# A change to a kernel

A Trainium2 kernel in raw Bass. Each change is traced through the code before it is run; then its result is given, and at the end why.

## The inputs

The reference program's inputs, by name, type and shape:

~~~text
x: float32 [8, 112, 512]
ctx_2048: float32 [8, 375, 512]
L0_xattn_q_w: float32 [512, 512]
L0_xattn_q_b: float32 [512]
L0_xattn_k_w: float32 [512, 512]
L0_xattn_k_b: float32 [512]
L0_xattn_v_w: float32 [512, 512]
L0_xattn_v_b: float32 [512]
L0_xattn_k_img_w: float32 [512, 512]
L0_xattn_k_img_b: float32 [512]
L0_xattn_v_img_w: float32 [512, 512]
L0_xattn_v_img_b: float32 [512]
L0_xattn_o_w: float32 [512, 512]
L0_xattn_o_b: float32 [512]
L0_xattn_norm_q_w: float32 [512]
L0_xattn_norm_k_w: float32 [512]
L0_xattn_norm_k_img_w: float32 [512]
L0_ffn_W1: float32 [8, 512, 1024]
L0_ffn_b1: float32 [8, 1024]
L0_ffn_W2: float32 [8, 1024, 1024]
L0_ffn_b2: float32 [8, 1024]
L0_ffn_W3: float32 [8, 1024, 512]
L0_ffn_b3: float32 [8, 512]
L0_ffn_Wg: float32 [512, 8]
L0_ffn_bg: float32 [8]
~~~

## The kernel

This version passes the check below. Parts that the changes do not touch are left out, as marked.

~~~python
from contextlib import ExitStack
import concourse.bass as bass
from concourse import mybir
F32 = mybir.dt.float32
F32R = mybir.dt.float32r
U32 = mybir.dt.uint32
I32 = mybir.dt.int32
ALU = mybir.AluOpType
ACT = mybir.ActivationFunctionType
AX = mybir.AxisListType
P = 128
B, L, D = 8, 112, 512
NC = D // P
NH, HD = 16, 32
IMG, KEYS = 257, 375
TXT = KEYS - IMG
IMGE = IMG + 1
KT = 3
TAIL = KEYS - 2 * P
KP = KEYS + 1
TOK = L + KEYS
E, H = 8, 1024
T = B * L
BLOCK = 256
# ... lines 25 to 29 left out
V_QB, V_KB, V_KIB, V_VB, V_VIB, V_NQ, V_NK, V_NKI = range(8)
# ... lines 31 to 43 left out
LAG = 2
FIRST, LAST, DONE = 0, B - 1, B
# ... lines 46 to 62 stand in the diff
    with ExitStack() as ctx:
        def sb(name, shape, dt=F32):
            return ctx.enter_context(nc.sbuf_tensor(name, shape, dt))
        def psum(name, shape):
            return ctx.enter_context(nc.psum_tensor(name, shape, F32))
        def sem(name):
            return ctx.enter_context(nc.semaphore(name))
        slots_d = nc.dram_tensor("slots_d", ((MAX_BLOCKS + 1) * BLOCK, D), F32).ap()
        xn2_d = nc.dram_tensor("xn2_d", (B, L, D), F32).ap()
        x1_d = nc.dram_tensor("x1_d", (B, L, D), F32).ap()
        vlast_d = nc.dram_tensor("vlast_d", (B, D), F32).ap()
# ... lines 74 to 80 stand in the diff
        a2 = sb("a2", [P, 2, NC, L], F32R)
        ident, ones = sb("ident", [P, P]), sb("ones", [P, P])
        upper, iota = sb("upper", [P, P]), sb("iota", [P, P])
        vec = sb("vec", [P, 8, NC])
        vbias, nq = sb("vbias", [P, NC]), sb("nq", [P, NC])
        obr = sb("obr", [P, D])
        wgs, bgr = sb("wgs", [P, NC, E]), sb("bgr", [P, E])
        b12s = sb("b12s", [P, E, 16])
        pidx, lneps, mhalf = sb("pidx", [P, 1]), sb("lneps", [P, 1]), sb("mhalf", [P, 4])
# ... lines 90 to 96 stand in the diff
        off = [0]
        def part(n):
            off[0] += n
            return scr[:, off[0] - n:off[0]]
        kn, vn = [None, None], [None, None]
        for i in (1, 0):
            even_at = off[0]
            kn[i] = part(NC * KP).rearrange("p (c k) -> p c k", c=NC)
            vn[i] = part(KT * D).rearrange("p (t d) -> p t d", t=KT)
        cr = part(NC * KEYS).rearrange("p (c k) -> p c k", c=NC)
        sq = part(NC * TOK).rearrange("p (c k) -> p c k", c=NC)
# ... lines 108 to 118 stand in the diff
        assert off[0] <= 14304
        lg = scr[:, 14304:14368].rearrange("p (b e) -> p b e", b=B)
        xt = xr[:, 0:NC * L].rearrange("p (c q) -> p c q", c=NC)
# ... lines 122 to 125 left out
        halves = c2[:, :].rearrange("p (i n) -> p i n", i=2)
        cH, cL = ((halves[:, i, 0:NC * IMGE].rearrange("p (c k) -> p c k", c=NC),
# ... lines 128 to 136 left out
        multiples, count = scr[:, 1200:1200 + FULL], scr[:, 1208:1208 + E]
        nblk, ends, base = scr[:, 840:848], scr[:, 848:856], scr[:, 856:864]
        slotf = scr[:, 864:880].rearrange("p (c b) -> p c b", c=2)
        cmpb = scr[:, 896:896 + 16 * E].rearrange("p (j e) -> p j e", e=E)
        ebf = scr[:, 1024:1040]
# ... lines 142 to 148 stand in the diff
        back = scr[:, off[0]:off[0] + 6 * D].rearrange("p (b d) -> p b d", b=6)
        rows_n = [back[:, i, :] for i in range(6)] + [xb, x1]
# ... lines 151 to 159 left out
        xTL = c2[:, 1024:2048].rearrange("p (c n) -> p c n", c=NC)
        b3s = xn
# ... lines 162 to 210 stand in the diff
            for i, m in enumerate(ORDER):
                if i >= 2:
                    sp.wait_ge(S["wh_done"], i - 1)
                    sp.wait_ge(S["wl_done"], i - 1)
                sp.dma_start(raw_w[i % 2], wT[m]).then_inc(wraw_in[i % 2], 16)
                if i == 0:
                    sp.dma_start(cr, ctxT[0]).then_inc(S["c_in"], 16)
                if i == 1:
# ... lines 219 to 231 stand in the diff
                    for r in range(0, ROWS, B):
                        n = min(B, ROWS - r)
                        sp.dma_start(by_partition[:, r:r + n, :], xr[:, :].unsqueeze(1).to_broadcast([P, n, D])).then_inc(S["zero_stored"], 16)
# ... lines 235 to 243 stand in the diff
                    sp.wait_ge(S["k_done"], NC * B)
                    for pc in range(3):
# ... lines 246 to 252 stand in the diff
                        sp.dma_start(back[0:L], xn2_d[0:6].rearrange("b l d -> l b d")).then_inc(S["rows_in"], 16)
# ... lines 254 to 275 stand in the diff
                    sp.wait_ge(S["eh_done"], pc - 3)
# ... lines 277 to 296 left out
                    sp.sem_inc(S["held"], 1)
            for slot in range(3):
                sp.wait_ge(raw_in[slot], 16 * 2 * (used + 1))
                sp.sem_inc(S["held"], 1)
# ... lines 301 to 303 left out
                sp.sem_inc(S["held"], 1)
            sp.sem_inc(S["experts_over"], 1)
# ... lines 306 to 311 left out
            sp.sem_inc(S["held"], 1)
            sp.wait_ge(S["b3_in"], 16 * (used + 1))
            sp.sem_inc(S["held"], 1)
            sp.wait_ge(S["out_done"], 16 * B)
        @block.gpsimd
        def _(pool):
# ... lines 318 to 327 left out
            pool.wait_ge(S["consts"], 1)
            def rstd(b_count, mv, ve, rs, tag):
                pool.wait_ge(S[tag + "_mv"], b_count)
# ... lines 331 to 371 stand in the diff
            for c in range(2):
# ... lines 373 to 383 left out
        def _(act):
# ... lines 385 to 393 left out
            def stage(name, b, p):
# ... lines 395 to 410 left out
                if name in ("qt", "kt"):
                    rows = L if name == "qt" else TXT
                    act.wait_ge(tile_ready[bank], cnt + 1)
                    act.activation(xn[0:rows, :], tiles[0:rows, bank, :], ACT.Copy).then_inc(tile_free[bank], 1)
                if name in ("k0", "k1", "k2", "k3"):
                    act.wait_ge(tile_ready[bank], cnt + 1)
                    c = int(name[1])
# ... lines 418 to 452 stand in the diff
            def body(b, p):
                for h in range(NH):
                    if h == 9 and has_tail(b):
                        act.wait_ge(S["gate_in"], b)
                        act.activation(xt, pvb[:, 0:NC * L].rearrange("p (c q) -> p c q", c=NC), ACT.Copy).then_inc(S["xt_done"], 1)
                    if h == 14 and has_prep(b):
                        split_queries(b + 1, 1 - p)
# ... lines 460 to 476 stand in the diff
                        split_ctx(act, b + 2, 0)
# ... lines 478 to 483 stand in the diff
                        for pc in range(3):
                            convert(0, pc)
                    if fixed(b, -1) and h == 15:
# ... lines 487 to 493 stand in the diff
                act.wait_ge(S["xT_ready"], j + 1)
                act.activation(xTH, xTb[:, :, :].rearrange("p b (c n) -> p (b c) n", n=BLOCK), ACT.Copy).then_inc(S["xTh_done"], 1)
            act.sem_inc(S["gel_done"], 4)
# ... lines 497 to 518 left out
                            split_input(j + 1)
# ... lines 520 to 531 stand in the diff
            dve.tensor_scalar(nq[:, :], vec[:, V_NQ, :], float(HD) ** -0.5, None, ALU.mult).then_inc(S["nq_done"], 1)
# ... lines 533 to 539 stand in the diff
                dve.sem_inc(S["aggr"], 1)
# ... lines 541 to 546 left out
                dve.tensor_tensor(wL(ORDER[i]), raw_w[i % 2], wH(ORDER[i]).bitcast(F32), ALU.subtract).then_inc(S["wl_done"], 1)
# ... lines 548 to 550 left out
            dve.wait_ge(S["x_in"], 16)
            ln_stats(1, xb, st1, mv1, "ln1")
            split_weights(1)
# ... lines 554 to 563 stand in the diff
                bank, cnt = tile_use(name, b)
                tile = tiles[:, bank, :]
                if name in ("v0", "v1", "v2", "qt", "kt", "k0", "k1", "k2", "k3"):
                    return
                if name == "o":
                    dve.wait_ge(tile_ready[bank], cnt + 1)
                    dve.wait_ge(S["xr_ob"], b)
# ... lines 571 to 583 stand in the diff
                    dve.tensor_tensor(xs2[:, 1, :, :], tile[:, 0:NC * L].rearrange("p (c q) -> p c q", c=NC),
                                      xs2[:, 0, :, :].bitcast(F32), ALU.subtract).then_inc(tile_free[bank], 1)
# ... lines 586 to 595 left out
            def split_keys_low(b, p, c):
                dve.wait_ge(S["kh_done"], NC * b + c + 1)
                dve.tensor_tensor(kL[:, c % 2, :], kn[p][:, c, :], kH[:, c % 2, :].bitcast(F32), ALU.subtract).then_inc(S["kl_done"], 1)
# ... lines 599 to 620 stand in the diff
            def body(b, p):
                for h in range(NH):
# ... lines 623 to 627 left out
                    if h == 12 and has_prep(b):
                        dve.wait_ge(S["squares"], (NC + 2) * (b + 2))
# ... lines 630 to 659 stand in the diff
                        ln_stats(b + 2, xb, st1, mv1, "ln1")
                    if h == 3 and has_prep(b) and not fixed(b, -1):
# ... lines 662 to 672 left out
                        dve.tensor_tensor(sq[:, 0, :], sq[:, 0, :], sq[:, 2, :], ALU.add).then_inc(S["sum_a"], 1)
# ... lines 674 to 676 left out
                    if h == 15 and has_tail(b) and not fixed(b, DONE):
                        dve.wait_ge(S["rows_stored"], 16 * b)
                    if fixed(b, DONE) and h in (2, 3, 8):
# ... lines 680 to 690 stand in the diff
                ins.then_inc(S["route"], 1)
                dve.wait_ge(S["route"], steps[0])
# ... lines 693 to 707 left out
            for b in range(B):
                last = dve.max_index(topi[0:L, b, :], top[0:L, b, :], gw[0:L, b, :])
# ... lines 710 to 713 left out
            number = bc(iota[0:L, 0:E].unsqueeze(1), full)
            dve.tensor_tensor(sel1[0:L], bc(tif[0:L, :, 0:1], full), number, ALU.is_equal)
# ... lines 716 to 722 stand in the diff
            after(dve.tensor_tensor(upto, notbelow, bc(nblk.unsqueeze(1), [P, E, E]), ALU.mult))
            after(dve.tensor_reduce(ends, upto, AX.X, ALU.add))
# ... lines 725 to 772 left out
        def _(pe):
            def three(out, wh, wl, xh, xl, start, stop):
                pe.matmul(out, wh, xh, start=start, stop=False)
                pe.matmul(out, wh, xl, start=False, stop=False)
                return pe.matmul(out, wl, xh, start=False, stop=stop)
            def stage(name, lo, hi, b, p):
# ... lines 779 to 814 left out
                elif name[0] == "v":
# ... lines 816 to 818 left out
                    for c in range(lo, hi):
# ... lines 820 to 822 left out
                        mm = pe.matmul(tile[0:rows, :], cl, wh[:, c, :], start=False, stop=(c == NC - 1))
                elif name == "ms":
                    pe.wait_ge(S["sum_b"], n + 1)
# ... lines 826 to 879 stand in the diff
                    elif has_heads(b):
# ... lines 881 to 885 left out
                    for name, lo, hi in FILL[h]:
                        if has(name, b):
                            if fixed(b, FIRST) and (name, lo) == ("v2", 0):
                                pe.wait_ge(S["wl_done"], 5)
                            if fixed(b, -1) and lo == 0 and name in ("qt", "kt", "v0"):
                                pe.wait_ge(S["wl_done"], 2 + ("qt", "kt", "v0").index(name))
# ... lines 892 to 904 stand in the diff
                    if h == 0 and fixed(b, FIRST):
                        pe.wait_ge(S["small_in"], 64)
                    if h == 5 and fixed(b, FIRST):
                        pe.wait_ge(S["wl_done"], 6)
                if fixed(b, -1):
                    pe.wait_ge(S["xll"], 1)
                    wh, wl = wv(WVI)
                    for c in range(NC):
                        pe.matmul(pvb[0:B, :], xl2[:, 0, c, :], wh[:, c, :], start=(c == 0), stop=False)
                        pe.matmul(pvb[0:B, :], xl2[:, 0, c, :], wl[:, c, :], start=False, stop=False)
# ... lines 915 to 928 stand in the diff
                pe.wait_ge(S["xTl_done"], j)
                for c in range(NC):
                    for t in range(2):
                        mm = pe.transpose(xTb[:, c // 2, (c % 2) * BLOCK + t * P:(c % 2) * BLOCK + (t + 1) * P],
# ... lines 933 to 1010 left out
~~~

## The check

Each version is built for the chip and then run in the instruction-level simulator with its race detector on. The run must end, and the outputs must be finite and agree with the reference within bounds. A version can fail by a data race, a semaphore race, a deadlock, NaN or inf, wrong values, a read of memory that it has not written, or a refusal by the build. The simulator fills memory that was never written with NaN and refuses most reads of bytes that still belong to an earlier tile.

## Change 1, to the kernel above

~~~diff
--- before.py
+++ after.py
@@ -46,17 +46,17 @@
 def tile_use(name, b):
     i = SLOT[name]
     before_o = i - (i > SLOT["o"])
-    if isinstance(b, int) and b < FIRST:
+    if b < FIRST:
         g = before_o - 1
-    elif isinstance(b, int) and b == FIRST:
+    elif b == FIRST:
         g = len(SLOT) - 2 + before_o
-    elif isinstance(b, int) and b >= LAST:
+    elif b >= LAST:
         g = 15 * LAST + 12 + {"v2": 0, "o": b - LAST + 1}[name]
     else:
-        return i % 3, 5 * b + 4 + i // 3
-    return g % 3, g // 3
+        g = 15 * b + 12 + i
+    return g % 2, g // 2
 FULL = -(-T // BLOCK)
-PARTS = (slice(0, IMGE), slice(2 * P, KEYS))
+PARTS = (slice(0, IMGE), slice(IMG, KEYS))
 ROWS = (MAX_BLOCKS + 1) * BLOCK // P
 ZERO_STORES = -(-ROWS // B)
 def cross_attention_moe(nc, x, ctxT, ctx_last, wT, vecs, o_b, wg, bg, experts, b12, b3, out):
@@ -74,7 +74,7 @@
         w2 = sb("w2", [P, 12 * PIECE], F32R)
         c2 = sb("c2", [P, 2 * NC * (IMGE + TAIL)], F32R)
         scr = sb("scr", [P, 14368])
-        kq = sb("kq", [P, 4 * KP + 2 * NC * L + 4 * 4 * L], F32R)
+        kq = sb("kq", [P, 4 * KP + 2 * NC * L], F32R)
         xb, xn, xr, x1 = sb("xb", [P, D]), sb("xn", [P, D]), sb("xr", [P, D]), sb("x1", [P, D])
         xs2 = sb("xs2", [P, 2, NC, L], F32R)
         qn = sb("qn", [P, 2, NC, L])
@@ -90,7 +90,11 @@
         st1, mv1, ve1, rs1 = sb("st1", [P, 6]), sb("mv1", [P, 2]), sb("ve1", [P, 1]), sb("rs1", [P, 1])
         st2, mv2, ve2, rs2 = sb("st2", [P, 6]), sb("mv2", [P, 2]), sb("ve2", [P, 1]), sb("rs2", [P, 1])
         msb, rr = sb("msb", [P, 4]), sb("rr", [P, 4])
-        nmax, sums, rsum = sb("nmax", [P, 4, 2]), sb("sums", [P, 4, 2]), sb("rsum", [P, 4, 2])
+        nmax, sums = sb("nmax", [P, 2, 4, 2]), sb("sums", [P, 2, 2, 4])
+        vx = sb("vx", [P, 2, D])
+        rx = sb("rx", [P, 2, 4, HD])
+        rbc, pvn, af = sb("rbc", [P, 2 * L]), sb("pvn", [P, 2 * L]), sb("af", [P, L])
+        rms = sb("rms", [P, TOK])
         xlT = sb("xlT", [P, NC, B])
         xl2 = sb("xl2", [P, 2, NC, B], F32R)
         vlast = x1[0:B, :]
@@ -108,11 +112,8 @@
         kH = kq[:, 0:2 * KP].rearrange("p (c k) -> p c k", c=2)
         kL = kq[:, 2 * KP:4 * KP].rearrange("p (c k) -> p c k", c=2)
         qH, qL = (kq[:, 4 * KP + i * NC * L:4 * KP + (i + 1) * NC * L].rearrange("p (c q) -> p c q", c=NC) for i in range(2))
-        qz_at = 4 * KP + 2 * NC * L
-        qzH, qzL = (kq[:, qz_at + i * 8 * L:qz_at + (i + 1) * 8 * L].rearrange("p (c j q) -> p c j q", c=2, j=4) for i in range(2))
         sqf = sq.rearrange("p c k -> p (c k)")
         ssum = sqf[:, 0:512]
-        diag = sqf[:, 2 * TOK:2 * TOK + 512]
         probs_at = off[0]
         probs = part(4 * KT * P).rearrange("p (s k) -> p s k", s=4)
         probT = part(8 * KT * L).rearrange("p (s t q) -> p s t q", s=8, t=KT)
@@ -142,7 +143,6 @@
         topi = sb("topi", [P, B, E], U32)
         slotu = sb("slotu", [P, 2, B], U32)
         topw = sb("topw", [P, 2, B])
-        rows_of = sb("rows_of", [P, 4])
         ebi = sb("ebi", [1, 16], I32)
         off[0] = even_at
         raw = [part(PIECE) for _ in range(4)]
@@ -162,49 +162,46 @@
         rows_y = [scr[:, even_at + i * D:even_at + (i + 1) * D] for i in range(12)] + [xs[:, 0, :], xs[:, 1, :]] + [
             gel[:, 2 * i:2 * i + 2, :].rearrange("p s n -> p (s n)") for i in range(2)]
         rows_x = [scr[:, i * D:(i + 1) * D] for i in range(5)] + [ys[:, 0, :], ys[:, 1, :], xb]
-        tiles = psum("tiles", [P, 3, 512])
-        scores = psum("scores", [P, 2, 512])
-        ptb = psum("ptb", [P, 2, 512])
+        tiles = psum("tiles", [P, 2, 512])
+        scores = psum("scores", [P, 4, 512])
+        ptb = psum("ptb", [P, 512])
         pvb = psum("pvb", [P, 512])
-        hid = [tiles[:, 0, :], tiles[:, 1, :], tiles[:, 2, :], pvb[:, :]]
-        xTb = scores
-        yb = ptb
+        hid = [tiles[:, 0, :], tiles[:, 1, :], ptb[:, :], pvb[:, :]]
+        xTb = scores[:, 0:2, :]
+        yb = scores[:, 2:4, :]
         S = {n: sem(n) for n in (
-            "vec_in", "small_in", "aggr", "rows_done", "held", "experts_over", "wh_done", "wl_done", "xl_in", "xlh", "xll", "consts", "zeroed", "zero_stored",
+            "vec_in", "small_in", "aggr", "held", "experts_over", "wh_done", "wl_done", "xl_in", "xlh", "xll", "consts", "zeroed", "zero_stored",
             "vbias_done", "nq_done", "vlast_mm", "vlast_sb", "vlast_out",
             "x_in", "c_in", "ch_done", "cl_done", "xr_in", "xr_ob", "ln1_stats", "ln1_mv", "ln1_var", "ln1_rstd", "xn_done",
             "ln2_stats", "ln2_mv", "ln2_var", "ln2_rstd", "xh_done",
-            "squares", "sum_a", "sum_b", "r_done", "diag_done", "q_done", "k_done", "qz_done", "qh_done", "ql_done", "kh_done", "kl_done", "rows_stored", "rows_in",
-            "vrow_in", "s_ready", "max_done", "exp_done", "rsum_done", "p_ready", "t_ready", "pt_done",
-            "pv_ready", "ah_done", "al_done", "x1_stored",
+            "squares", "sum_a", "sum_b", "r_done", "rms_done", "q_done", "k_done", "qh_done", "ql_done", "kh_done", "kl_done", "rows_stored", "rows_in",
+            "s_ready", "max_done", "exp_done", "rsum_done", "t_ready", "pt_done",
+            "pv_ready", "rb_done", "pv_read", "a_done", "cleared", "ah_done", "al_done", "x1_stored",
             "xg_done", "gate_in", "lg_done", "xt_done", "gate_ready", "route", "g_exp", "rank_ready", "slotu_done", "slots_done", "scattered", "b3_in",
             "eh_done", "el_done", "y_piece", "hid_ready", "gel_done", "hh_done", "hl_done",
             "xs_in", "xT_ready", "xTh_done", "xTl_done", "y_sb", "y_out", "x1_in", "fin_a", "fin_b", "out_done")}
-        tile_ready = [sem(f"tile_ready{i}") for i in range(3)]
-        tile_free = [sem(f"tile_free{i}") for i in range(3)]
+        tile_ready = [sem(f"tile_ready{i}") for i in range(2)]
+        tile_free = [sem(f"tile_free{i}") for i in range(2)]
         wraw_in = [sem(f"wraw_in{i}") for i in range(2)]
         raw_in = [sem(f"raw_in{i}") for i in range(4)]
+        vrow_in = [sem(f"vrow_in{i}") for i in range(2)]
         fin_in = [sem(f"fin_in{i}") for i in range(B)]
         def taken(eng, name, b):
             bank, cnt = tile_use(name, b)
             eng.wait_ge(tile_free[bank], cnt + 1)
         block = ctx.enter_context(nc.Block())
-        def bodies(eng, body):
-            body(-1, 1)
-            body(FIRST, 0)
-            with eng.Fori(0, (B - 2) // 2) as i:
-                body(2 * i + 1, 1)
-                body(2 * i + 2, 0)
-            body(LAST, 1)
-            body(DONE, 0)
-        fixed = lambda b, v: isinstance(b, int) and b == v
+        def bodies(body):
+            for b in range(-1, DONE + 1):
+                body(b, b % 2)
+        fixed = lambda b, v: b == v
         has_prep = lambda b: not (fixed(b, LAST) or fixed(b, DONE))
         has_tail = lambda b: not (fixed(b, -1) or fixed(b, FIRST))
         has_heads = lambda b: not (fixed(b, -1) or fixed(b, DONE))
         has = lambda name, b: {"o": has_tail, "v2": has_heads}.get(name, has_prep)(b)
+        c_part = lambda halves: (halves[0], halves[1][:, :, 1:TAIL])
         def split_ctx(act, n, i):
             act.wait_ge(S["c_in"], 16 * n)
-            act.activation(cH[i], cr[:, :, PARTS[i]], ACT.Copy).then_inc(S["ch_done"], 1)
+            act.activation(c_part(cH)[i], cr[:, :, PARTS[i]], ACT.Copy).then_inc(S["ch_done"], 1)
         @block.sync
         def _(sp):
             sp.dma_start(vec[:, :, :], vecs).then_inc(S["vec_in"], 16)
@@ -219,13 +216,17 @@
                     sp.dma_start(xb[0:L, :], x[0]).then_inc(S["x_in"], 16)
                     sp.dma_start(xlT[:, :, :], ctx_last).then_inc(S["xl_in"], 16)
             def body(b, p):
+                if has_heads(b):
+                    if b > 1:
+                        sp.wait_ge(S["pv_ready"], NC * (b - 1))
+                    sp.dma_start(vx[0:1, p, :], vlast_d[b:b + 1, :]).then_inc(vrow_in[p], 16)
                 if has_prep(b):
-                    if not isinstance(b, int) or b < LAST - 1:
+                    if b < LAST - 1:
                         sp.wait_ge(S["ch_done"], 2 * (b + 2))
                         sp.wait_ge(S["cl_done"], 2 * (b + 2))
-                        sp.dma_start(cr, ctxT[bass.ds(b + 2, 1)].rearrange("a p c k -> (a p) c k")).then_inc(S["c_in"], 16)
+                        sp.dma_start(cr, ctxT[b + 2]).then_inc(S["c_in"], 16)
                         sp.wait_ge(S["xn_done"], b + 2)
-                        sp.dma_start(xb[0:L, :], x[bass.ds(b + 2, 1)].rearrange("a p d -> (a p) d")).then_inc(S["x_in"], 16)
+                        sp.dma_start(xb[0:L, :], x[b + 2]).then_inc(S["x_in"], 16)
                 if fixed(b, -1):
                     sp.wait_ge(S["zeroed"], 1)
                     by_partition = slots_d.rearrange("(p r) d -> p r d", p=P)
@@ -235,9 +236,7 @@
                     sp.wait_ge(S["vlast_sb"], 1)
                     sp.dma_start(vlast_d, vlast).then_inc(S["vlast_out"], 16)
                     sp.wait_ge(S["vlast_out"], 16)
-                if has_heads(b):
-                    taken(sp, "v2", b)
-                    sp.dma_start(vn[p][0:1, KT - 1, :], vlast_d[bass.ds(b, 1), :]).then_inc(S["vrow_in"], 16)
+                    sp.wait_ge(S["cleared"], 1)
                 if fixed(b, LAST):
                     sp.wait_ge(S["pv_ready"], NC * LAST)
                     sp.wait_ge(S["cl_done"], 2 * B)
@@ -246,7 +245,7 @@
                         sp.dma_start(raw[pc], experts[0, pc]).then_inc(raw_in[pc], 16)
                 if has_tail(b):
                     taken(sp, "o", b)
-                    sp.dma_start(x1_d[bass.ds(b - 1, 1)].rearrange("a p d -> (a p) d"), x1[0:L, :]).then_inc(S["x1_stored"], 16)
+                    sp.dma_start(x1_d[b - 1], x1[0:L, :]).then_inc(S["x1_stored"], 16)
                     if fixed(b, DONE):
                         sp.wait_ge(S["pv_ready"], NC * B)
                         sp.wait_ge(S["rows_stored"], 16 * LAST)
@@ -254,22 +253,14 @@
                         sp.dma_start(xb[0:L, :], xn2_d[6]).then_inc(S["rows_in"], 16)
                     else:
                         sp.wait_ge(S["xg_done"], b)
-                        sp.dma_start(xn2_d[bass.ds(b - 1, 1)].rearrange("a p d -> (a p) d"), x1[0:L, :]).then_inc(S["rows_stored"], 16)
+                        sp.dma_start(xn2_d[b - 1], x1[0:L, :]).then_inc(S["rows_stored"], 16)
                 if has_heads(b):
                     if has_tail(b):
                         sp.wait_ge(S["gate_ready"], b)
                     if fixed(b, FIRST):
                         sp.wait_ge(S["zero_stored"], 16 * ZERO_STORES)
-                    sp.dma_start(xr[0:L, :], x[bass.ds(b, 1)].rearrange("a p d -> (a p) d")).then_inc(S["xr_in"], 16)
-            body(-1, 1)
-            body(FIRST, 0)
-            with sp.Fori(0, (B - 2) // 2 - 1) as i:
-                body(2 * i + 1, 1)
-                body(2 * i + 2, 0)
-            body(LAST - 2, 1)
-            body(LAST - 1, 0)
-            body(LAST, 1)
-            body(DONE, 0)
+                    sp.dma_start(xr[0:L, :], x[b]).then_inc(S["xr_in"], 16)
+            bodies(body)
             sp.wait_ge(S["pv_ready"], NC * B)
             for pc in range(3, PIECES):
                 if pc >= 4:
@@ -331,41 +322,20 @@
                 pool.tensor_tensor(ve[0:L, :], mv[0:L, 1:2], lneps[0:L, :], ALU.add).then_inc(S[tag + "_var"], 1)
                 pool.wait_ge(S[tag + "_var"], b_count)
                 pool.tensor_tensor(rs[0:L, :], ve[0:L, :], mhalf[0:L, 0:1], ALU.pow).then_inc(S[tag + "_rstd"], 1)
-            def head_queries(b, p, c):
-                if not (fixed(b, 0) and c < 2):
-                    pool.wait_ge(S["s_ready"], NH * b + 4 * (c - 1))
-                for dst, src, ready in ((qzH, qH, "qh_done"), (qzL, qL, "ql_done")):
-                    pool.wait_ge(S[ready], b + 1)
-                    last = pool.tensor_tensor(dst[:, c % 2, :, :], src[:, c:c + 1, :].bitcast(F32).to_broadcast([P, 4, L]),
-                                              rows_of[:, :].unsqueeze(2).to_broadcast([P, 4, L]), ALU.mult)
-                last.then_inc(S["qz_done"], 1)
             def body(b, p):
-                if has_heads(b):
-                    head_queries(b, p, 1)
                 if has_prep(b):
                     rstd(b + 2, mv1, ve1, rs1, "ln1")
-                if has_heads(b):
-                    head_queries(b, p, 2)
                 if has_tail(b):
                     rstd(b, mv2, ve2, rs2, "ln2")
-                if has_heads(b):
-                    head_queries(b, p, 3)
                 if has_prep(b):
-                    n = b + 1
                     taken(pool, "ms", b)
                     pool.tensor_tensor(rr[:, :], msb[:, :], mhalf[:, :], ALU.pow).then_inc(S["r_done"], 1)
-                    pool.wait_ge(S["r_done"], n + 1)
-                    if fixed(b, -1):
-                        pool.wait_ge(S["nq_done"], 3)
-                    pool.tensor_tensor(diag.rearrange("p (t n) -> p t n", t=4), ident[:, :].unsqueeze(1).to_broadcast([P, 4, P]),
-                                       rr[:, :].unsqueeze(2).to_broadcast([P, 4, P]), ALU.mult).then_inc(S["diag_done"], 1)
-                    head_queries(b + 1, 1 - p, 0)
                 if has_heads(b):
                     if fixed(b, FIRST):
                         pool.wait_ge(S["small_in"], 64)
                     pool.wait_ge(S["xr_in"], 16 * (b + 1))
                     pool.tensor_tensor(xr[0:L, :], xr[0:L, :], obr[0:L, :], ALU.add).then_inc(S["xr_ob"], 1)
-            bodies(pool, body)
+            bodies(body)
             pool.wait_ge(S["slotu_done"], 1)
             pool.wait_ge(S["zero_stored"], 16 * ZERO_STORES)
             pool.wait_ge(S["rows_in"], 32)
@@ -418,35 +388,47 @@
                     bias = vec[:, V_KIB, c:c + 1]
                     act.activation(sq[:, c, L:L + IMG], tiles[:, bank, 0:IMG], ACT.Square, bias=bias).then_inc(S["squares"], 1)
                     act.activation(kn[1 - p][:, c, 0:IMG], tiles[:, bank, 0:IMG], ACT.Identity, bias=bias).then_inc(tile_free[bank], 1)
+                if name == "rb":
+                    act.wait_ge(tile_ready[bank], cnt + 1)
+                    if not fixed(b, -1):
+                        act.wait_ge(S["k_done"], NC * (b + 1))
+                    act.activation(rms[:, :], tiles[:, bank, 0:TOK], ACT.Copy).then_inc(tile_free[bank], 1)
                 if name == "kx":
                     taken(act, "kx", b)
                     act.activation(sq[:, :, L + IMG:TOK], kn[1 - p][:, :, IMG:KEYS], ACT.Square).then_inc(S["squares"], 1)
             def split_keys(b, p, c):
                 act.wait_ge(S["k_done"], NC * b + c + 1)
                 if not (fixed(b, 0) and c < 2):
-                    act.wait_ge(S["s_ready"], NH * b + 4 * (c - 1))
+                    act.wait_ge(S["s_ready"], NC * b + c - 1)
                 act.activation(kH[:, c % 2, :], kn[p][:, c, :], ACT.Copy).then_inc(S["kh_done"], 1)
             def split_queries(b, p):
                 act.wait_ge(S["q_done"], b + 1)
                 if not fixed(b, 0):
-                    act.wait_ge(S["qz_done"], NC * b)
+                    act.wait_ge(S["s_ready"], NC * b)
                 act.activation(qH, qn[:, p, :, :], ACT.Copy).then_inc(S["qh_done"], 1)
             def weigh(b, p, h):
-                s = h % 4
-                act.wait_ge(S["max_done"], NH * b + h + 1)
-                act.activation(probs[0:L, s, 0:IMG], scores[0:L, h % 2, 0:IMG], ACT.Exp,
-                               bias=nmax[0:L, s, 0:1], accum_out=sums[0:L, s, 0:1])
-                act.activation(probs[0:L, s, IMG:KEYS], scores[0:L, h % 2, IMG:KEYS], ACT.Exp,
-                               bias=nmax[0:L, s, 1:2], accum_out=sums[0:L, s, 1:2]).then_inc(S["exp_done"], 1)
+                s, g = h % 4, (h // 4) % 2
+                act.wait_ge(S["max_done"], (NH * b + h) // 2 + 1)
+                if not (fixed(b, 0) and h < 4):
+                    act.wait_ge(S["t_ready"], NH * b + h - 3)
+                if not (fixed(b, 0) and h < 8):
+                    act.wait_ge(S["rsum_done"], NC * b + h // 4 - 1)
+                act.activation(probs[0:L, s, 0:IMG], scores[0:L, s, 0:IMG], ACT.Exp,
+                               bias=nmax[0:L, g, s, 0:1], accum_out=sums[0:L, g, 0, s:s + 1])
+                act.activation(probs[0:L, s, IMG:KEYS], scores[0:L, s, IMG:KEYS], ACT.Exp,
+                               bias=nmax[0:L, g, s, 1:2], accum_out=sums[0:L, g, 1, s:s + 1]).then_inc(S["exp_done"], 1)
             def take_transposed(b, h):
                 act.wait_ge(S["t_ready"], NH * b + h + 1)
                 if not (fixed(b, 0) and h < 8):
                     act.wait_ge(S["pv_ready"], NC * b + h // 4 - 1)
-                act.activation(probT[:, h % 8, :, :], ptb[:, h % 2, 0:KT * L].rearrange("p (t q) -> p t q", t=KT),
+                act.activation(probT[:, h % 8, :, :], ptb[:, 0:KT * L].rearrange("p (t q) -> p t q", t=KT),
                                ACT.Copy).then_inc(S["pt_done"], 1)
-            def take_attended(b, g):
+            def take_sums(b, g):
                 act.wait_ge(S["pv_ready"], NC * b + g + 1)
-                act.activation(a2[:, 0, g, :], pvb[:, 0:L], ACT.Identity, bias=vbias[:, g:g + 1]).then_inc(S["ah_done"], 1)
+                act.activation(rbc[:, :], pvb[:, 2 * L:4 * L], ACT.Copy).then_inc(S["rb_done"], 1)
+            def attended_high(b, g):
+                act.wait_ge(S["a_done"], NC * b + g + 1)
+                act.activation(a2[:, 0, g, :], af[:, :], ACT.Copy).then_inc(S["ah_done"], 1)
             def convert(use, slot):
                 act.wait_ge(raw_in[slot], 16 * (use + 1))
                 act.activation(EH[slot], raw[slot], ACT.Copy).then_inc(S["eh_done"], 1)
@@ -460,17 +442,21 @@
                         split_keys(b + 1, 1 - p, 0)
                     if fixed(b, -1) and h in WEIGHTS_AT:
                         split_weights(WEIGHTS_AT[h])
-                    if h == 2 and has_tail(b):
-                        take_attended(b - 1, 3)
-                    if has_heads(b):
+                    if h % 4 and has_heads(b):
                         weigh(b, p, h)
                     if h < LAG:
                         if has_tail(b):
                             take_transposed(b - 1, NH - LAG + h)
                     elif has_heads(b):
                         take_transposed(b, h - LAG)
+                    if h == 2 and has_tail(b):
+                        take_sums(b - 1, 3)
+                    if h == 3 and has_tail(b):
+                        attended_high(b - 1, 3)
                     if h in (6, 10, 14) and has_heads(b):
-                        take_attended(b, (h - 6) // 4)
+                        take_sums(b, (h - 6) // 4)
+                    if h in (7, 11, 15) and has_heads(b):
+                        attended_high(b, (h - 7) // 4)
                     if h in KEYS_HIGH_AT and has_heads(b):
                         split_keys(b, p, KEYS_HIGH_AT[h])
                     if h == 0 and has_prep(b) and not fixed(b, -1):
@@ -478,6 +464,8 @@
                     for name in STAGE_AT[h]:
                         if has(name, b):
                             stage(name, b, p)
+                    if h % 4 == 0 and has_heads(b):
+                        weigh(b, p, h)
                     if h == 2 and has_prep(b) and not fixed(b, -1):
                         split_ctx(act, b + 2, 1)
                     if fixed(b, DONE) and h == 3:
@@ -487,7 +475,7 @@
                         act.wait_ge(S["vlast_mm"], 1)
                         act.activation(vlast, pvb[0:B, :], ACT.Copy).then_inc(S["vlast_sb"], 1)
                         act.wait_ge(S["vbias_done"], 1)
-            bodies(act, body)
+            bodies(body)
             act.wait_ge(S["route"], 3)
             act.activation(ex[0:L], lg[0:L], ACT.Exp).then_inc(S["g_exp"], 1)
             def split_input(j):
@@ -520,12 +508,11 @@
         @block.vector
         def _(dve):
             dve.wait_ge(S["consts"], 1)
-            dve.memset(rows_of[:, :], 0.0).then_inc(S["rows_done"], 1)
-            dve.wait_ge(S["rows_done"], 1)
+            dve.memset(vx[:, :, :], 0.0).then_inc(S["cleared"], 1)
+            for half in (cH, cL):
+                dve.memset(half[1][:, :, 0:1].bitcast(F32), 0.0)
             for i in range(2):
                 dve.memset(kn[i][:, :, KEYS:KP], 0.0)
-            for j in range(4):
-                dve.memset(rows_of[HD * j:HD * j + HD, j:j + 1], 1.0)
             dve.tensor_scalar(ident[:, :], iota[:, :], pidx[:, 0:1], None, ALU.is_equal).then_inc(S["nq_done"], 1)
             dve.tensor_scalar(upper[:, :], iota[:, :], pidx[:, 0:1], None, ALU.is_gt).then_inc(S["nq_done"], 1)
             dve.wait_ge(S["vec_in"], 16)
@@ -533,7 +520,7 @@
             dve.tensor_tensor(vbias[:, :], vec[:, V_VB, :], vec[:, V_VIB, :], ALU.add).then_inc(S["vbias_done"], 1)
             def split_ctx_low(n, i):
                 dve.wait_ge(S["ch_done"], 2 * n - 1 + i)
-                dve.tensor_tensor(cL[i], cr[:, :, PARTS[i]], cH[i].bitcast(F32), ALU.subtract).then_inc(S["cl_done"], 1)
+                dve.tensor_tensor(c_part(cL)[i], cr[:, :, PARTS[i]], c_part(cH)[i].bitcast(F32), ALU.subtract).then_inc(S["cl_done"], 1)
             def ln_stats(count, src, st, mv, tag):
                 dve.bn_stats(st[0:L, :], src[0:L, :]).then_inc(S[tag + "_stats"], 1)
                 dve.wait_ge(S[tag + "_stats"], count)
@@ -554,10 +541,10 @@
             ln_apply(1, xn[0:L, :], xb, mv1, rs1, "ln1", "xn_done")
             dve.wait_ge(S["xlh"], 1)
             dve.tensor_tensor(xl2[:, 1, :, :], xlT[:, :, :], xl2[:, 0, :, :].bitcast(F32), ALU.subtract).then_inc(S["xll"], 1)
-            def normalise_keys(tile, p, c):
+            def normalise_keys(p, c):
                 k = kn[p][:, c, :]
-                dve.scalar_tensor_tensor(k[:, 0:IMG], k[:, 0:IMG], vec[:, V_NKI, c:c + 1], tile[:, L:L + IMG], ALU.mult, ALU.mult)
-                dve.scalar_tensor_tensor(k[:, IMG:KEYS], k[:, IMG:KEYS], vec[:, V_NK, c:c + 1], tile[:, L + IMG:TOK],
+                dve.scalar_tensor_tensor(k[:, 0:IMG], k[:, 0:IMG], vec[:, V_NKI, c:c + 1], rms[:, L:L + IMG], ALU.mult, ALU.mult)
+                dve.scalar_tensor_tensor(k[:, IMG:KEYS], k[:, IMG:KEYS], vec[:, V_NK, c:c + 1], rms[:, L + IMG:TOK],
                                          ALU.mult, ALU.mult).then_inc(S["k_done"], 1)
             def stage(name, b, p):
                 n = b + 1
@@ -571,13 +558,13 @@
                     dve.tensor_tensor(x1[0:L, :], tile[0:L, :], xr[0:L, :], ALU.add).then_inc(tile_free[bank], 1)
                     return
                 if name == "rb":
-                    dve.wait_ge(tile_ready[bank], cnt + 1)
+                    taken(dve, "rb", b)
                     taken(dve, "k3", b)
                     for c in range(NC):
                         q = qn[:, 1 - p, c, :]
-                        last = dve.scalar_tensor_tensor(q, q, nq[:, c:c + 1], tile[:, 0:L], ALU.mult, ALU.mult)
+                        last = dve.scalar_tensor_tensor(q, q, nq[:, c:c + 1], rms[:, 0:L], ALU.mult, ALU.mult)
                     last.then_inc(S["q_done"], 1)
-                    normalise_keys(tile, 1 - p, 0)
+                    normalise_keys(1 - p, 0)
                     return
                 if name == "xT":
                     dve.wait_ge(S["xh_done"], n + 1)
@@ -599,22 +586,24 @@
             def split_queries_low(b, p):
                 dve.wait_ge(S["qh_done"], b + 1)
                 dve.tensor_tensor(qL, qn[:, p, :, :], qH.bitcast(F32), ALU.subtract).then_inc(S["ql_done"], 1)
-            def maxima(b, h):
-                dve.wait_ge(S["s_ready"], NH * b + h + 1)
-                dve.tensor_reduce(nmax[0:L, h % 4, 0:1], scores[0:L, h % 2, 0:IMG], AX.X, ALU.max, negate=True)
-                dve.tensor_reduce(nmax[0:L, h % 4, 1:2], scores[0:L, h % 2, IMG:KEYS], AX.X, ALU.max, negate=True).then_inc(S["max_done"], 1)
-            def normalise(b, h):
-                s = h % 4
-                dve.wait_ge(S["exp_done"], NH * b + h + 1)
-                dve.reciprocal(rsum[0:L, s, :], sums[0:L, s, :]).then_inc(S["rsum_done"], 1)
-                dve.wait_ge(S["rsum_done"], NH * b + h + 1)
-                dve.tensor_scalar(probs[0:L, s, 0:IMG], probs[0:L, s, 0:IMG], rsum[0:L, s, 0:1], None, ALU.mult)
-                dve.tensor_scalar(probs[0:L, s, IMG:KEYS], probs[0:L, s, IMG:KEYS], rsum[0:L, s, 1:2], None,
-                                  ALU.mult).then_inc(S["p_ready"], 1)
+            def maxima(b, g, i):
+                dve.wait_ge(S["s_ready"], NC * b + g + 1)
+                of = nmax[0:L, g % 2, 2 * i:2 * i + 2, :]
+                dve.tensor_reduce(of[:, :, 0], scores[0:L, 2 * i:2 * i + 2, 0:IMG], AX.X, ALU.max, negate=True)
+                dve.tensor_reduce(of[:, :, 1], scores[0:L, 2 * i:2 * i + 2, IMG:KEYS], AX.X, ALU.max, negate=True).then_inc(S["max_done"], 1)
+            def invert_sums(b, g):
+                dve.wait_ge(S["exp_done"], NH * b + 4 * g + 4)
+                if not (fixed(b, 0) and g < 1):
+                    dve.wait_ge(S["pv_ready"], NC * b + g)
+                dve.reciprocal(rx[0:L], sums[0:L, g % 2, :, :].unsqueeze(3).to_broadcast([L, 2, 4, HD])).then_inc(S["rsum_done"], 1)
+            def attended(b, g):
+                dve.wait_ge(S["rb_done"], NC * b + g + 1)
+                dve.tensor_tensor(pvn[:, :], pvb[:, 0:2 * L], rbc[:, :], ALU.mult).then_inc(S["pv_read"], 1)
+                dve.wait_ge(S["pv_read"], NC * b + g + 1)
+                dve.scalar_tensor_tensor(af[:, :], pvn[:, 0:L], vbias[:, g:g + 1], pvn[:, L:2 * L], ALU.add, ALU.add).then_inc(S["a_done"], 1)
             def attended_low(b, g):
                 dve.wait_ge(S["ah_done"], NC * b + g + 1)
-                dve.scalar_tensor_tensor(a2[:, 1, g, :], pvb[:, 0:L], vbias[:, g:g + 1], a2[:, 0, g, :].bitcast(F32),
-                                         ALU.add, ALU.subtract).then_inc(S["al_done"], 1)
+                dve.tensor_tensor(a2[:, 1, g, :], af[:, :], a2[:, 0, g, :].bitcast(F32), ALU.subtract).then_inc(S["al_done"], 1)
             def convert(q, slot):
                 dve.wait_ge(S["eh_done"], q + 1)
                 dve.tensor_tensor(EL[slot], raw[slot], EH[slot].bitcast(F32), ALU.subtract).then_inc(S["el_done"], 1)
@@ -630,30 +619,30 @@
                         dve.tensor_tensor(sq[:, 1, :], sq[:, 1, :], sq[:, 3, :], ALU.add).then_inc(S["sum_a"], 1)
                         dve.wait_ge(S["sum_a"], 2 * (b + 2))
                         dve.tensor_tensor(sq[:, 0, :], sq[:, 0, :], sq[:, 1, :], ALU.add).then_inc(S["sum_b"], 1)
-                    if has_heads(b):
-                        maxima(b, h)
-                    if h == 0:
-                        if has_tail(b):
-                            normalise(b - 1, NH - 1)
-                    elif has_heads(b):
-                        normalise(b, h - 1)
+                    if h % 4 == 0 and has_heads(b):
+                        maxima(b, h // 4, 0)
+                        maxima(b, h // 4, 1)
+                    if h == 1 and has_tail(b):
+                        invert_sums(b - 1, 3)
+                    if h in (5, 9, 13) and has_heads(b):
+                        invert_sums(b, (h - 5) // 4)
                     if h == 14 and has_prep(b):
                         split_queries_low(b + 1, 1 - p)
                         split_keys_low(b + 1, 1 - p, 0)
                     if h in (6, 10, 14) and has_heads(b):
-                        attended_low(b, (h - 6) // 4)
+                        attended(b, (h - 6) // 4)
+                    if h in (7, 11, 15) and has_heads(b):
+                        attended_low(b, (h - 7) // 4)
                     if h in KEYS_AT and (has_prep if h > 1 else has_heads)(b):
                         c, step = KEYS_AT[h]
-                        bank = tile_use("rb", b + step)[0]
-                        normalise_keys(tiles[:, bank, :], p if step else 1 - p, c)
-                        if c == NC - 1:
-                            dve.wait_ge(S["k_done"], NC * (b + 1))
-                            dve.sem_inc(tile_free[bank], 1)
+                        normalise_keys(p if step else 1 - p, c)
                     if h in KEYS_LOW_AT and has_heads(b):
                         split_keys_low(b, p, KEYS_LOW_AT[h])
                     if h in (1, 3) and has_prep(b) and not fixed(b, -1):
                         split_ctx_low(b + 2, h // 2)
                     if h == 2 and has_tail(b):
+                        attended(b - 1, 3)
+                    if h == 3 and has_tail(b):
                         attended_low(b - 1, 3)
                     if h == 2 and has_prep(b) and not fixed(b, -1):
                         dve.wait_ge(S["x_in"], 16 * (b + 2))
@@ -680,11 +669,10 @@
                         convert((2, 3, 8).index(h), (2, 3, 8).index(h))
                     if h == 12 and has_tail(b):
                         dve.wait_ge(S["gate_ready"], b)
-                        dst = lg[0:L, b - 1:b, :] if fixed(b, LAST) or fixed(b, DONE) else lg[0:L, bass.ds(b - 1, 1), :]
-                        dve.tensor_tensor(dst, pvb[0:L, 0:E].unsqueeze(1), bgr[0:L, :].unsqueeze(1), ALU.add).then_inc(S["lg_done"], 1)
+                        dve.tensor_tensor(lg[0:L, b - 1:b, :], pvb[0:L, 0:E].unsqueeze(1), bgr[0:L, :].unsqueeze(1), ALU.add).then_inc(S["lg_done"], 1)
                     if h == 0 and fixed(b, FIRST):
                         dve.wait_ge(S["small_in"], 64)
-            bodies(dve, body)
+            bodies(body)
             steps = [0]
             def after(ins):
                 steps[0] += 1
@@ -716,7 +704,7 @@
             after(dve.tensor_tensor(sel2[0:L], bc(tif[0:L, :, 1:2], full), number, ALU.is_equal))
             after(dve.tensor_tensor(msk[0:L], sel1[0:L], sel2[0:L], ALU.add))
             dve.wait_ge(S["rank_ready"], 1)
-            after(dve.tensor_reduce(count, ptb[:, 0, 0:B * E].rearrange("p (b e) -> p e b", b=B), AX.X, ALU.add))
+            after(dve.tensor_reduce(count, ptb[:, 0:B * E].rearrange("p (b e) -> p e b", b=B), AX.X, ALU.add))
             after(dve.tensor_tensor(begun, bc(count.unsqueeze(2), [P, E, FULL]), bc(multiples.unsqueeze(1), [P, E, FULL]), ALU.is_gt))
             after(dve.tensor_reduce(nblk, begun, AX.X, ALU.add))
             after(dve.tensor_scalar(nblk[:, 0:1], nblk[:, 0:1], 1.0, None, ALU.max))
@@ -826,54 +814,60 @@
                     for t in range(4):
                         mm = pe.matmul(tile[:, t:t + 1], ssum[:, t * P:(t + 1) * P], ones[:, 0:1], start=True, stop=True)
                 elif name == "rb":
-                    pe.wait_ge(S["diag_done"], n + 1)
-                    mm = pe.matmul(tile[:, :], ones[:, :], diag, start=True, stop=True)
+                    pe.wait_ge(S["r_done"], n + 1)
+                    for t in range(4):
+                        mm = pe.transpose(tile[:, t * P:(t + 1) * P], rr[:, t:t + 1].to_broadcast([P, P]), ident[:, :])
                 elif name == "o":
-                    if lo == 0:
-                        pe.wait_ge(S["al_done"], NC * b)
                     wh, wl = wv(WO)
                     for c in range(lo, hi):
+                        pe.wait_ge(S["al_done"], NC * (b - 1) + c + 1)
                         pe.matmul(tile[0:L, :], a2[:, 0, c, :], wh[:, c, :], start=(c == 0), stop=False)
                         pe.matmul(tile[0:L, :], a2[:, 0, c, :], wl[:, c, :], start=False, stop=False)
                         mm = pe.matmul(tile[0:L, :], a2[:, 1, c, :], wh[:, c, :], start=False, stop=(c == NC - 1))
                 if hi == GROUPS[name]:
                     mm.then_inc(tile_ready[bank], 1)
-            def score(b, p, h):
-                if h % 4 == 0:
-                    pe.wait_ge(S["qz_done"], NC * b + h // 4 + 1)
-                    pe.wait_ge(S["kl_done"], NC * b + h // 4 + 1)
-                if not (fixed(b, 0) and h < 2):
-                    pe.wait_ge(S["exp_done"], NH * b + h - 1)
-                c = (h // 4) % 2
-                three(scores[0:L, h % 2, 0:KP], qzH[:, c, h % 4, :], qzL[:, c, h % 4, :], kH[:, c, :], kL[:, c, :], True, True).then_inc(S["s_ready"], 1)
+            def score(b, p, g):
+                pe.wait_ge(S["ql_done"], b + 1)
+                pe.wait_ge(S["kl_done"], NC * b + g + 1)
+                if not (fixed(b, 0) and g == 0):
+                    pe.wait_ge(S["exp_done"], NH * b + 4 * g)
+                for n, (q, k) in enumerate(((qH, kH), (qH, kL), (qL, kH))):
+                    for i in range(4):
+                        of = slice(HD * i, HD * i + HD)
+                        mm = pe.matmul(scores[0:L, i, 0:KP], q[of, g, :], k[of, g % 2, :], start=(n == 0), stop=(n == 2))
+                mm.then_inc(S["s_ready"], 1)
             def transpose(b, h):
-                pe.wait_ge(S["p_ready"], NH * b + h + 1)
-                if not (fixed(b, 0) and h < 2):
-                    pe.wait_ge(S["pt_done"], NH * b + h - 1)
+                pe.wait_ge(S["exp_done"], NH * b + h + 1)
+                if not (fixed(b, 0) and h < 1):
+                    pe.wait_ge(S["pt_done"], NH * b + h)
                 for t in range(KT):
-                    mm = pe.transpose(ptb[:, h % 2, t * L:(t + 1) * L], probs[0:L, h % 4, t * P:(t + 1) * P], ident[0:L, 0:L])
+                    mm = pe.transpose(ptb[:, t * L:(t + 1) * L], probs[0:L, h % 4, t * P:(t + 1) * P], ident[0:L, 0:L])
                 mm.then_inc(S["t_ready"], 1)
             def attend(b, p, g):
                 pe.wait_ge(S["pt_done"], NH * b + 4 * g + 4)
                 if g == 0:
-                    pe.wait_ge(S["vrow_in"], 16 * (b + 1))
-                pe.wait_ge(S["al_done"], NC * b + g)
+                    pe.wait_ge(vrow_in[p], 16 * (b // 2 + 1))
+                if not (fixed(b, 0) and g == 0):
+                    pe.wait_ge(S["pv_read"], NC * b + g)
                 if g in (1, 2) and has_tail(b):
                     pe.wait_ge(S[("xt_done", "lg_done")[g - 1]], b)
-                for t in range(KT):
-                    rows = P if t < 2 else TAIL
+                for n, (v, rows, t) in enumerate(((vn[p][:, 0, :], P, 0), (vn[p][:, 1, :], P, 1), (vx[:, p, :], TAIL, 2), (vn[p][:, 2, :], TAIL, 2))):
+                    to = slice(0, L) if n < 3 else slice(L, 2 * L)
                     for i in range(4):
                         h = 4 * g + i
-                        mm = pe.matmul(pvb[HD * i:HD * i + HD, 0:L], vn[p][0:rows, t, HD * h:HD * h + HD],
-                                       probT[0:rows, h % 8, t, :], start=(t == 0), stop=(t == KT - 1))
+                        pe.matmul(pvb[HD * i:HD * i + HD, to], v[0:rows, HD * h:HD * h + HD],
+                                  probT[0:rows, h % 8, t, :], start=(n in (0, 3)), stop=(n in (2, 3)))
+                pe.wait_ge(S["rsum_done"], NC * b + g + 1)
+                for i in range(2):
+                    mm = pe.transpose(pvb[:, (2 + i) * L:(3 + i) * L], rx[0:L, i].rearrange("p j d -> p (j d)"), ident[0:L, 0:L])
                 mm.then_inc(S["pv_ready"], 1)
             def body(b, p):
                 if fixed(b, -1):
                     pe.wait_ge(S["nq_done"], 3)
                     pe.wait_ge(S["wl_done"], 1)
                 for h in range(NH):
-                    if has_heads(b):
-                        score(b, p, h)
+                    if h % 4 == 0 and has_heads(b):
+                        score(b, p, h // 4)
                     if h < LAG:
                         if has_tail(b):
                             transpose(b - 1, NH - LAG + h)
@@ -892,13 +886,13 @@
                             stage(name, lo, hi, b, p)
                     if h == 8 and has_tail(b):
                         pe.wait_ge(S["xg_done"], b)
-                        pe.wait_ge(S["al_done"], NC * b + has_heads(b))
+                        pe.wait_ge(S["pv_read"], NC * b + has_heads(b))
                         for c in range(NC):
                             mm = pe.transpose(pvb[:, c * L:(c + 1) * L], x1[0:L, c * P:(c + 1) * P], ident[0:L, 0:L])
                         mm.then_inc(S["gate_in"], 1)
                     if h == 11 and has_tail(b):
                         pe.wait_ge(S["xt_done"], b)
-                        pe.wait_ge(S["al_done"], NC * b + 2 * has_heads(b))
+                        pe.wait_ge(S["pv_read"], NC * b + 2 * has_heads(b))
                         for c in range(NC):
                             mm = pe.matmul(pvb[0:L, 0:E], xt[:, c, :], wgs[:, c, :], start=(c == 0), stop=(c == NC - 1))
                         mm.then_inc(S["gate_ready"], 1)
@@ -915,14 +909,14 @@
                         mm = pe.matmul(pvb[0:B, :], xl2[:, 1, c, :], wh[:, c, :], start=False, stop=(c == NC - 1))
                     mm.then_inc(S["vlast_mm"], 1)
                     pe.wait_ge(S["vlast_sb"], 1)
-            bodies(pe, body)
+            bodies(body)
             pe.wait_ge(S["route"], 11)
             mask = msk[0:L].rearrange("p b e -> p (b e)")
             pe.matmul(scores[0:L, 1, 0:B * E], upper[0:L, 0:L], mask, start=True, stop=False)
             for b in range(B - 1):
                 pe.matmul(scores[0:L, 1, (b + 1) * E:B * E].rearrange("p (b e) -> p b e", e=E), ones[0:L, 0:L],
                           msk[0:L, b:b + 1, :].to_broadcast([L, B - 1 - b, E]), start=False, stop=(b == B - 2))
-            pe.matmul(ptb[:, 0, 0:B * E], ones[0:L, :], mask, start=True, stop=True).then_inc(S["rank_ready"], 1)
+            pe.matmul(ptb[:, 0:B * E], ones[0:L, :], mask, start=True, stop=True).then_inc(S["rank_ready"], 1)
             pe.wait_ge(S["slots_done"], 1)
             def turn(j):
                 pe.wait_ge(S["xs_in"], 16 * (j + 1))
~~~

### Trace

1. The hunks, in the diff's order.
   - `tile_use`: tile slots go from three banks to two, and `b` is always an integer. `PARTS[1]` becomes 257:375.
   - `kq` loses 1792 columns. `nmax` and `sums` gain a parity axis. `vx`, `rx`, `rbc`, `pvn`, `af`, `rms` are new. `rsum`, `diag`, `qzH`, `qzL` and `rows_of` go.
   - PSUM: `tiles` 2 banks, `scores` 4, `ptb` 1, `pvb` 1; `hid`, `xTb`, `yb` are remapped.
   - Semaphores: `rb_done`, `pv_read`, `a_done`, `cleared`, `rms_done` and two `vrow_in` are new. `bodies` is a Python loop.
   - Sync: the last image value row now goes into `vx`. Pool: head queries and `diag` are removed.
   - Activation: `rms` copy, new weigh order, `take_sums`, `attended_high`. Vector: maxima by pairs of banks, `invert_sums`, `attended`.
   - PE: `rb` by transposes, `score` by K=32 row tiles, `attend` with unnormalised probabilities, waits moved to `pv_read`.

2. PSUM space: 2+4+1+1 = 8 banks, the whole of PSUM. The widest rows are 512 columns, with KP=376 and 4L=448. This closes.

3. SBUF. The `back` view ends at 14304 if 3040 + 4·PIECE + 3072 = 14304, which gives PIECE=2048, assuming nothing else is allocated there. In bytes: `w2` 98304, `scr` 57472, `c2` 12064, `kq` 2400·4=9600, four rows 8192, `xs2`+`qn`+`a2` 10752, four squares 2048, `obr` 2048, the gate/bias/vec tensors about 800. The new six are 4096+1024+896+896+448+1948=9308. Small ones add about 1100. The sum is near 211700, against about 208 KiB = 212992. It is tight but inside on the printed lines. Some declarations and views are left out, including those of `xs`, `ys` and `gel`, so whether any aliases the shortened `kq` cannot be seen.

4. Tile numbering. With `v2` at slot 0, as the `before_o - 1` form implies, b=-1 uses g=0..12, b=0 uses 13..26, and b=1 starts at 15+12=27. LAST has 117 and 118, DONE 119. Banks alternate and counts are dense, so each `tile_free` value belongs to one use. The `rb` bank was freed by a Vector `sem_inc`; that is gone and the `rms` copy increments instead, once. With two banks PE waits for use g-2 instead of g-3. `FILL` and `STAGE_AT` are left out, so a cycle there cannot be traced fully. The Activation loop moves `weigh` of h%4==0 after the stages, so evacuation no longer waits for that group's scores.

5. `rb`: `pe.transpose(tile[...], rr[:, t:t+1].to_broadcast([P, P]), ident)` gives out[m,n]=rr[n,t], the needed broadcast along partitions. fp32 goes to fp32. `rms` is overwritten only after `k_done` NC*(b+1); at b=0 that is 4, all chunks of batch 0. Readers wait `taken(dve, "rb", b)`. Is `rr` rewritten while PE reads it? Pool waits for the next `ms` to be evacuated, which follows a later PE instruction, and the Trainium skill (TensorE page) says MATMULs complete in program order. Closed.

6. `score`: for head i, q and k come from partitions 32i..32i+31 and the output goes to `scores[0:L, i, 0:KP]`. Do four row tiles share a bank? Each i has its own bank, which is the condition the Trainium skill's PSUM page sets, and starts at 0/32/64/96 are legal tile rows. Within a bank the three products come from one row tile, start only at n=0. Bank reuse waits `exp_done` NH*b+4g: b=0, g=1 needs 4. The maxima precede those exps through `max_done`.

7. Key and query rings. Chunk c reuses slot c-2, whose group is done at `s_ready` NC*b+c-1: c=2, b=0 gives 1; c=0, b=1 gives 3, which is group 2 of batch 0. `split_queries` for b=1 waits 4, all of batch 0. The low halves follow `kh_done` and `qh_done`. Closed.

8. Softmax buffers. `max_done` rises by two per group; h=5, b=0 waits 3, the first pair of group 1. `probs` slot h%4 waits `t_ready` NH*b+h-3: h=4 needs 1. `sums` parity waits `rsum_done`: h=8 needs 1, group 0. `nmax` parity is guarded because `s_ready` of group g implies all earlier exps. `ptb` is one bank, and transpose h waits `pt_done` h. `probT` waits for group h//4-2. All counts agree.

9. `attend`. Image goes to columns 0:L over three pieces (n=0,1,2), text to L:2L (n=3), reciprocals to 2L:4L. Does n=3's start clear the image bits? It does, but the image sum is complete by then and data stay. Each head writes its own quadrant. Text in tiles 0 and 1 would be missing only if text keys lay below 256; text begins at 257, so all of it is in tile 2. Image key 256 is row 0 of tile 2, supplied by `vx`, whose other rows are zero.

10. Row 0 of text values must now be zero. `c_part` writes columns 1:119 (118 wide, equal to 257:375) and the memsets zero column 0 of both halves, ahead of the Vector instruction that raises `cl_done`. The product row is then zero. The memset goes through `.bitcast(F32)` into a float32r tensor; zero needs no rounding, but the Trainium skill does not say whether the build accepts that producer.

11. `vx` row: at b=2 the DMA waits `pv_ready` 4, all groups of batch 0, and the first DMAs follow `cleared`. PE waits `vrow_in[p]` 16*(b//2+1), one buffer per semaphore. The old DMA waited `taken(sp, "v2", b)`, so `vrow_in` used to order the `v2` evacuation before `attend`. What does so now? `attend` waits `pt_done` of head 4g+3, issued on Activation at step 5; that engine is in-order, so an evacuation by it before step 5 is covered. Moreover the next use of that bank waits for it. The step of `v2` lies in left-out lines; this remains a small open point.

12. Denominators. `rx` is rewritten after `pv_ready` NC*b+g, the last transposes. `attend` waits `rsum_done` NC*b+g+1, raised at Vector steps 5, 9, 13 and 1. `take_sums` reads `pvb` after `pv_ready`; `attended` reads after `rb_done`; PE's next write waits `pv_read`. So no two engines meet in that bank. The gate waits at h=8 and 11 need 4b+1 and 4b+2, after groups 0 and 1.

13. `af`: Activation reads it after `a_done`; `attended_low` waits `ah_done` before the next `attended` on Vector. `vbias` is added once, to unit-sum weights, as it should be. The `o` product waits `al_done` chunk by chunk. Group 3's low half moves from step 2 to step 3, so a Vector consumer of `o` at step 2 would hang; those tables are left out.

14. After the loop: `rank_ready` uses `ptb` and `scores` bank 1, `hid[2]` is `ptb`, `yb` is banks 2 and 3. All attention reads are over by `route`, and turns wait `slots_done`. No overlap is visible.

15. Weighing: no certain fault is found. The riskiest new accesses are PE's `vn` read without the old `vrow_in` chain, likely covered by `pt_done`, and `pvb`, closed by `pe.wait_ge(S["pv_read"], NC * b + g)`. What remains possible is a two-bank cycle or a build refusal over the memset or space. The forecast is a pass.

Verdict before the run: it passes the check (chance of passing: 66 in 100).

### Result

The version passed the check. It also gave the right result on a Trainium2 chip.

## Why change 1 passed

A near version failed with a semaphore race:

~~~text
SemaphoreRace: PE (I-4009) waits for semaphore $147 vrow_in >= 16, which can be met by SP (I-84) (incremented it to 16) and also by SP (I-92) (incremented it to 32): on hardware the wait may pass after either.
~~~

From that version to this one:

~~~diff
--- before.py
+++ after.py
@@ -176,5 +176,5 @@
             "ln2_stats", "ln2_mv", "ln2_var", "ln2_rstd", "xh_done",
             "squares", "sum_a", "sum_b", "r_done", "rms_done", "q_done", "k_done", "qh_done", "ql_done", "kh_done", "kl_done", "rows_stored", "rows_in",
-            "vrow_in", "s_ready", "max_done", "exp_done", "rsum_done", "t_ready", "pt_done",
+            "s_ready", "max_done", "exp_done", "rsum_done", "t_ready", "pt_done",
             "pv_ready", "rb_done", "pv_read", "a_done", "cleared", "ah_done", "al_done", "x1_stored",
             "xg_done", "gate_in", "lg_done", "xt_done", "gate_ready", "route", "g_exp", "rank_ready", "slotu_done", "slots_done", "scattered", "b3_in",
@@ -185,4 +185,5 @@
         wraw_in = [sem(f"wraw_in{i}") for i in range(2)]
         raw_in = [sem(f"raw_in{i}") for i in range(4)]
+        vrow_in = [sem(f"vrow_in{i}") for i in range(2)]
         fin_in = [sem(f"fin_in{i}") for i in range(B)]
         def taken(eng, name, b):
@@ -219,5 +220,5 @@
                     if b > 1:
                         sp.wait_ge(S["pv_ready"], NC * (b - 1))
-                    sp.dma_start(vx[0:1, p, :], vlast_d[b:b + 1, :]).then_inc(S["vrow_in"], 16)
+                    sp.dma_start(vx[0:1, p, :], vlast_d[b:b + 1, :]).then_inc(vrow_in[p], 16)
                 if has_prep(b):
                     if b < LAST - 1:
@@ -846,5 +847,5 @@
                 pe.wait_ge(S["pt_done"], NH * b + 4 * g + 4)
                 if g == 0:
-                    pe.wait_ge(S["vrow_in"], 16 * (b + 1))
+                    pe.wait_ge(vrow_in[p], 16 * (b // 2 + 1))
                 if not (fixed(b, 0) and g == 0):
                     pe.wait_ge(S["pv_read"], NC * b + g)
~~~

The most fragile place is the DMA that fills `vx`. It now opens the SP body and waits only for `pv_ready >= NC * (b - 1)`, which covers batch b-2, and at b = 0 and 1 it has no such wait. The DMAs of batches 0 and 1 can therefore both be in flight. From b = 2 on, the `gate_ready` wait in the SP body of batch b-1 holds the next row DMA until PE has passed batch b-1's `vrow_in` wait.

In the near version both raised one `vrow_in`. The message says that PE's wait for 16 can be met by I-84, to 16, and also by I-92, to 32; these are likely the DMAs of b = 0 and b = 1. The rule in the message is that a wait may pass after either increment. The Trainium skill's DMA page gives the chip's reason: completions come in +1 steps per engine, so a second DMA in flight can fill the first one's count.

Here `.then_inc(vrow_in[p], 16)` and `pe.wait_ge(vrow_in[p], 16 * (b // 2 + 1))` split the counts by parity. Batches 0 and 1 each wait for 16 on their own semaphore, batch 2 for 32. Batch 2's DMA waits `pv_ready` 4, after batch 0's wait has passed.

The kernel before the change had a single `vrow_in`, protected by `taken(sp, "v2", b)`: `v2` of batch b follows on PE the group 0 `attend` of batch b-1, the one that waits `vrow_in`.

The trace in hindsight. The forecast was right. Step 11 decided it, but only partly: it counts `pv_ready` 4 and notes "one buffer per semaphore", yet never says that two row DMAs can be in flight. Its worry, and the first of the two riskiest accesses of step 15, is the order of the `v2` evacuation instead.

Step 12 is false at the end: "need 4b+1 and 4b+2" fails at `DONE`, where `has_heads` is false and both waits are for 32.

The pass settles the space total of step 3, the zeroing memset of step 10, the `v2` order of step 11, the feared hang of step 13 and the two-bank cycle of step 4 for this build and simulator. Steps 3, 4, 11 and 13 rested partly on left-out lines.

To carry over. When a DMA is moved ahead of the wait that kept it behind the previous batch's consumer, check whether two DMAs can now be in flight on one semaphore, and count each buffer's semaphore separately.
